# A change to a kernel

A Trainium2 kernel in raw Bass. Each change is traced through the code before it is run; then its result is given, and at the end why.

## The inputs

From the reference program:

~~~python
kernel_name = 'mk_gps_d2_gnn_r8_344d21'
~~~

The reference program's inputs, by name, type and shape:

~~~text
x: float32 [1250, 1024]
src: int32 [21250]
dst: int32 [21250]
L0_gnn_rms_w: float32 [1024]
L0_gnn_W_down: float32 [1024, 256]
L0_gnn_Wl: float32 [256, 256]
L0_gnn_Wr: float32 [256, 256]
L0_gnn_att: float32 [4, 64]
L0_gnn_W_up: float32 [256, 1024]
L0_mix_Wq: float32 [1024, 1024]
L0_mix_bq: float32 [1024]
L0_mix_Wk: float32 [1024, 1024]
L0_mix_bk: float32 [1024]
L0_mix_Wv: float32 [1024, 1024]
L0_mix_bv: float32 [1024]
L0_mix_Wo: float32 [1024, 1024]
L0_mix_bo: float32 [1024]
L0_ffn_gate_w: float32 [1024, 8]
L0_ffn_w1: float32 [8, 1024, 512]
L0_ffn_w2: float32 [8, 512, 1024]
L1_gnn_W_self0: float32 [1024, 1024]
L1_gnn_W_neigh0: float32 [1024, 1024]
L1_gnn_b0: float32 [1024]
L1_gnn_W_self1: float32 [1024, 1024]
L1_gnn_W_neigh1: float32 [1024, 1024]
L1_gnn_b1: float32 [1024]
L1_mix_w_qkv: float32 [1024, 3072]
L1_mix_w_o: float32 [1024, 1024]
L1_ffn_Wg: float32 [1024, 8]
L1_ffn_W1: float32 [8, 1024, 256]
L1_ffn_W2: float32 [8, 256, 1024]
~~~

## The kernel

This version passes the check below. Parts that the changes do not touch are left out, as marked.

~~~python
import math
import concourse.bass as bass
from concourse import mybir
from contextlib import ExitStack
F32 = mybir.dt.float32
F32R = mybir.dt.float32r
BF16 = mybir.dt.bfloat16
F16 = mybir.dt.float16
I32 = mybir.dt.int32
U32 = mybir.dt.uint32
ALU = mybir.AluOpType
ACT = mybir.ActivationFunctionType
AX = mybir.AxisListType
N = 1250
D = 1024
P = 128
R = 125
T = N // R
# ... lines 19 to 22 left out
BANK = 512
# ... lines 24 to 28 left out
def move_rows(eng, to, from_, sem):
    for a, b in SPREAD:
        eng.dma_start(to[a:b], from_[a:b]).then_inc(sem, 16)
class Link:
    def __init__(self, eng, sem, base=0):
        self.eng, self.sem, self.base, self.count = eng, sem, base, 0
    def __call__(self, ins):
        self.count += 1
        ins.then_inc(self.sem, 1)
        self.eng.wait_ge(self.sem, self.base + self.count)
class Phase:
# ... lines 40 to 48 left out
    def sb(self, name, shape, dt):
        return self.ctx.enter_context(self.nc.sbuf_tensor(f"{self.name}_{name}", shape, dt))
    def ps(self, name, shape, dt=F32):
        return self.ctx.enter_context(self.nc.psum_tensor(f"{self.name}_{name}", shape, dt))
    def sem(self, name):
        self.held.append(self.nc.alloc_semaphore(f"{self.name}_{name}"))
        return self.held[-1]
    def sems(self, name, n):
        return [self.sem(f"{name}{i}") for i in range(n)]
# ... lines 58 to 68 left out
class Fill:
    def __init__(self, ph, scores):
        self.hole = ph.sb("hole", [R, HOLE], F32)
        self.s_fill = ph.sem("filled")
# ... lines 73 to 75 left out
        self.count = LANDED * len(self.left)
# ... lines 77 to 80 left out
def norm_phase(nc, name, src, act_hi, act_lo, ident, dst=None, rms=None, normalize=True, load=None, counts=None):
    with Phase(nc, name) as ph:
# ... lines 83 to 91 left out
        s_x = ph.sems("x_in", 2)
        s_var, s_dev, s_y = ph.sem("var"), ph.sem("dev"), ph.sem("y")
        s_tr, s_hi, s_lo = ph.sem("tr"), ph.sem("hi"), ph.sem("lo")
        s_out = ph.sems("out", 2)
        s_link, s_sq, s_rms, s_rdev = ph.sem("link"), ph.sem("sq"), ph.sem("rms"), ph.sem("rdev")
        rows = src.rearrange("(t p) c -> t p c", p=R)
        out_rows = dst.rearrange("(t p) c -> t p c", p=R) if dst is not None else None
        with nc.Block() as block:
            @block.sync
            def _(sp):
                if counts is not None:
                    counts.load(sp)
                if dst is not None:
                    for h in range(2):
                        sp.sem_inc(s_out[h], LANDED)
                def rows_in(t):
                    if t >= 2:
                        sp.wait_ge(s_x[t % 2], LANDED * (t // 2))
# ... lines 110 to 131 left out
            def _(dve):
                if counts is not None:
                    counts.vector(dve)
                def statistics(i, link):
                    for h in range(2):
                        dve.wait_ge(s_x[h], LANDED * i + LANDED)
# ... lines 138 to 145 left out
                def normal(i, link):
# ... lines 147 to 151 left out
                    for h in range(2):
# ... lines 153 to 157 left out
                        dve.tensor_scalar(y[:, h, :], x[:, bass.ds(2 * i + h, 1), :].rearrange("p t c -> p (t c)"), mv[:, h, 0:1], rstd[:, h:h + 1],
                                          ALU.subtract, ALU.mult).then_inc(s_y, 1)
                def remainder(i):
                    for h in range(2):
                        dve.wait_ge(s_hi, 2 * i + h + 1)
                        for b in range(2):
                            cols = slice(4 * b, 4 * b + 4)
                            at = bass.ds(2 * R * i + R * h, R)
# ... lines 166 to 169 left out
                dve.sem_inc(s_lo, 2)
# ... lines 171 to 183 left out
                if rms is not None:
                    dve.wait_ge(s_sq, T + 2)
                    dve.tensor_scalar(rms[:, :], sumsq[:, :], 1.0 / D, 1e-6, ALU.mult, ALU.add).then_inc(s_rms, 1)
                    dve.wait_ge(s_rdev, 1)
                    dve.reciprocal(rms[:, :], sumsq[:, :]).then_inc(s_rms, 1)
                    dve.wait_ge(s_rms, 2)
            @block.scalar
            def _(act):
                act.sem_inc(s_sq, 2)
                with act.Fori(0, T // 2) as i:
# ... lines 194 to 196 left out
                    for h in range(2):
                        if rms is not None:
                            act.wait_ge(s_y, 2 * i + h + 1)
                            act.wait_ge(s_sq, 2 * i + h + 2)
                            act.activation(square[:, :], y[:, h, :], ACT.Square,
                                           accum_out=sumsq[:, bass.ds(2 * i + h, 1)]).then_inc(s_sq, 1)
# ... lines 203 to 207 left out
                if rms is not None:
                    act.wait_ge(s_rms, 1)
                    act.activation(sumsq[:, :], rms[:, :], ACT.Sqrt).then_inc(s_rdev, 1)
            @block.tensor
            def _(pe):
                def pair(i):
                    for h in range(2):
                        if normalize:
                            pe.wait_ge(s_y, 2 * i + h + 1)
                        else:
                            pe.wait_ge(s_x[h], LANDED * i + LANDED)
# ... lines 219 to 224 left out
                if counts is not None:
                    counts.tensor(pe)
                pe.sem_inc(s_tr, 2)
                if normalize:
                    with pe.Fori(0, T // 2) as i:
                        pair(i)
                else:
                    for i in range(T // 2):
                        pair(i)
HID = 256
HEADS = 4
HD = HID // HEADS
EDGES = 21250
ET = EDGES // R
# ... lines 239 to 245 stand in the diff
MIX_END = COUNT_BATCHES + SLAB_BATCHES * (D // (2 * HD))
# ... lines 247 to 252 stand in the diff
    return pe.matmul(out, lhs[1], rhs[0], start=False, stop=last)
class GatWeights:
    def __init__(self, ph, rms_w, w_down, wl, wr, att):
        self.sources = rms_w, w_down, wl, wr, att
# ... lines 257 to 263 stand in the diff
        sp.dma_start(self.wd[:, :, :], w_down.rearrange("(k p) n -> p k n", p=P)).then_inc(self.s_w, 16)
        sp.dma_start(self.gain[:, :], rms_w.rearrange("(k p) -> p k", p=P),
# ... lines 266 to 272 stand in the diff
        s_w, s_wlr, s_att = weights.s_w, weights.s_wlr, weights.s_att
# ... lines 274 to 283 stand in the diff
        s_xm, s_xo, s_st = ph.sem("xm"), ph.sem("xo"), ph.sems("st", 2)
        units = [(m, c) for m in range(KH) for c in range(len(CHUNKS))]
        with nc.Block() as block:
            @block.sync
            def _(sp):
                fill.issue(sp, 10)
# ... lines 290 to 296 stand in the diff
            def _(dve):
                dve.wait_ge(s_w, 32)
                for k in range(KD):
                    dve.tensor_scalar(wd[:, k, :], wd[:, k, :], gain[:, k:k + 1], None, ALU.mult).then_inc(s_gain, 1)
                dve.wait_ge(s_whi, 1)
                dve.tensor_tensor(wd_lo[:, :, :], wd[:, :, :], wd_hi[:, :, :].bitcast(F32), ALU.subtract) \
                   .then_inc(s_wlo, 1)
# ... lines 304 to 328 stand in the diff
                    act.activation(d_hi[:, m, o:o + n], bank[u % 4][:, 0:n], ACT.Copy).then_inc(s_hi, 1)
                for t in range(T):
                    act.wait_ge(s_xm, t + 1)
# ... lines 332 to 338 stand in the diff
                for u, (m, c) in enumerate(units):
                    o, n = CHUNKS[c]
                    if u >= 4:
                        pe.wait_ge(s_lo, u - 3)
                    for k in range(KD):
                        w = slice(m * P, (m + 1) * P)
                        ins = mm3(pe, bank[u % 4][:, 0:n], (wd_hi[:, k, w], wd_lo[:, k, w]),
                                  (act_hi[:, k, o:o + n], act_lo[:, k, o:o + n]), k == 0, k == KD - 1)
# ... lines 347 to 356 stand in the diff
                    ins.then_inc(s_xm, 1)
class Edges:
    def __init__(self, ph, src, dst, att, xl, xr, scores, loops):
# ... lines 360 to 433 stand in the diff
        self.u = first if g is None else 0
    def left(self):
        return self.u < BATCHES
    def step(self):
        e, dve, u = self.edges, self.dve, self.u
# ... lines 439 to 455 stand in the diff
LAID = GROUPS * HOTS_DEEP // 2
class Counts:
    def __init__(self, ph, src, dst, ident, edges, fill):
        self.src, self.dst, self.ident, self.edges, self.fill = src, dst, ident, edges, fill
        self.rows_i = ph.sb("rows_i", [PAIRS, 2, 2 * R], I32)
        self.rows = ph.sb("rows", [PAIRS, 2, 2 * R], F32)
        self.ends = ph.sb("ends", [R, 2, 2, 2 * PAIRS], F32)
        self.local = ph.sb("local", [R, T, 2, 2 * PAIRS], F32)
        self.lim = ph.sb("lim", [PAIRS, 2], F32)
        self.lim_diag = ph.sb("lim_diag", [PAIRS, 2, PAIRS], F32)
        self.ones = ph.sb("ones", [PAIRS, T], F32)
        self.first = ph.sb("first", [T, 2], F32)
        self.tile_i = ph.sb("tile_i", [T, 1], I32)
        self.group_i = ph.sb("group_i", [T, GROUPS, HOTS_DEEP // 2], I32)
        self.group = ph.sb("group", [T, GROUPS, HOTS_DEEP // 2], F32)
        self.out_of = ph.sb("out_of", [T, 2, PAIRS], F32)
        self.before = ph.sb("before", [T, T], F32)
        self.span = ph.sb("span", [T, 4], F32)
        self.span_i = ph.sb("span_i", [T, 4], I32)
        self.node_i = ph.sb("node_i", [R, N], I32)
# ... lines 476 to 479 left out
        self.s_iota, self.s_link, self.s_lim, self.s_pl = ph.sem("iota"), ph.sem("link"), ph.sem("lim"), ph.sem("pl")
# ... lines 481 to 498 left out
        first, group, local = self.first, self.group, self.local
        link = Link(dve, self.s_link)
# ... lines 501 to 539 left out
        pm, rows, ones, span, before = self.pm, self.rows, self.ones, self.span, self.before
# ... lines 541 to 558 left out
def count_phase(nc, ident, at, deg_inv, heavy, counts, edges):
    spans, node, local, ends, nil, pm = counts.spans, counts.node, counts.local, counts.ends, counts.nil, counts.pm
    TURN = HOTS_DEEP
    with Phase(nc, "count") as ph:
# ... lines 563 to 569 left out
        pa = ph.ps("pa", [R, 3, BANK])
        pt = ph.ps("pt", [R, 3, BANK])
        s_hot, s_used, s_a, s_cp = ph.sem("hot"), ph.sem("used"), ph.sem("a"), ph.sem("cp")
        s_at, s_sb, s_st, s_link = ph.sem("at"), ph.sem("sb"), ph.sem("st"), ph.sem("link")
        with nc.Block() as block:
            @block.sync
            def _(sp):
                counts.fill.issue(sp, len(counts.fill.left))
                for t in range(T):
                    sp.wait_ge(s_sb, t + 1)
                    move_rows(sp, at[t], a_tr, s_st)
                sp.wait_ge(s_st, LANDED * T)
            @block.gpsimd
            def _(pool):
                edges.gpsimd(pool, 0, COUNT_BATCHES)
            @block.vector
            def _(dve):
# ... lines 587 to 593 stand in the diff
                    with dve.Fori(0, num) as i:
                        for j in range(TURN):
                            q = (lo + i) * (TURN // 2) + j // 2
                            dve.wait_ge(s_used, TURN * (base + i) + j + 1)
                            dve.tensor_scalar(hot_d[:, j, :], node[:, 0:R], local[:, t, j % 2, bass.ds(q, 1)], None,
                                              ALU.is_equal)
                            dve.tensor_scalar(hot_s[:, j, :], node[:, :], ends[:, 0, j % 2, bass.ds(q, 1)], None,
                                              ALU.is_equal).then_inc(s_hot, 1)
                    while todo.u < COUNT_BATCHES * t // (T - 1):
                        todo.step()
                dve.wait_ge(s_cp, T)
                link(dve.tensor_reduce(deg_inv[:, :], deg[:, :, :], AX.X, ALU.add))
                link(dve.tensor_reduce(over[:, :], deg_inv[:, :], AX.X, ALU.max))
# ... lines 607 to 612 left out
            def _(act):
                for t in range(T + 1):
# ... lines 615 to 621 left out
                    if t:
                        act.wait_ge(s_at, t)
                        if t >= 2:
                            act.wait_ge(s_st, LANDED * (t - 1))
# ... lines 626 to 631 left out
            def _(pe):
                pe.sem_inc(s_used, TURN)
# ... lines 634 to 643 left out
                for t in range(T):
                    lo, num, base = spans(pe, t)
# ... lines 646 to 664 left out
def gat_phase(nc, scores, at, xl, ident, w_up, bias, part, dst):
    with Phase(nc, "gat") as ph:
        sc = ph.sb("sc", [R, DEEP, N, HEADS], F32)
        cnt = ph.sb("cnt", [R, DEEP, T, R], F32)
        rows_x = ph.sb("rows_x", [R, T, HID], F32)
# ... lines 670 to 675 left out
        gat = [ph.sb(f"gat_{s}", [P, KH, R], F32R) for s in ("hi", "lo")]
        raw = ph.sb("raw", [P, KH, D], F32)
        up = [ph.sb(f"up_{s}", [P, KH, D], F32R) for s in ("hi", "lo")]
# ... lines 679 to 684 left out
        s_x, s_one = ph.sem("x"), ph.sem("one")
        s_sc, s_cnt, s_loop, s_top = ph.sems("sc", DEEP), ph.sems("cnt", DEEP), ph.sem("loop"), ph.sem("top")
        s_p, s_pt, s_w, s_o = ph.sem("p"), ph.sem("pt"), ph.sem("w"), ph.sem("o")
        s_res, s_rt, s_hi, s_lo, s_link = ph.sem("res"), ph.sem("rt"), ph.sem("hi"), ph.sem("lo"), ph.sem("link")
        s_raw, s_uhi, s_ulo, s_bias = ph.sem("raw"), ph.sem("uhi"), ph.sem("ulo"), ph.sem("bias")
        s_rows, s_biased, s_up, s_add, s_st = ph.sems("rows", DEEP), ph.sem("biased"), ph.sem("up"), ph.sem("add"), ph.sems("st", DEEP)
# ... lines 691 to 695 left out
        def every_tile(eng, tile):
            tile(0, 0, 1, first=True)
            with eng.Fori(0, (T - 2) // DEEP) as i:
                for u in range(DEEP):
                    tile(DEEP * i + u + 1, (u + 1) % DEEP, i + (u + 2) // DEEP + 1)
            tile(T - 1, (T - 1) % DEEP, None, last=True)
        with nc.Block() as block:
            @block.sync
            def _(sp):
                def tile(t):
                    if t >= DEEP:
                        sp.wait_ge(s_p, at_head(t - DEEP + 1, 0))
                        sp.wait_ge(s_w, at_head(t - DEEP + 1, 0))
                    move_rows(sp, sc[:, t % DEEP, :, :].rearrange("p s h -> p (s h)"), scored[t], s_sc[t % DEEP])
                    move_rows(sp, cnt[:, t % DEEP, :, :], at[t], s_cnt[t % DEEP])
                def rows(t):
                    if t >= DEEP:
                        sp.wait_ge(s_st[t % DEEP], LANDED * (t // DEEP))
                    move_rows(sp, rows_sb[:, t % DEEP, :], part[t * R:(t + 1) * R, :], s_rows[t % DEEP])
                def store(t):
# ... lines 716 to 722 stand in the diff
                rows(0)
                for t in range(2, DEEP):
                    tile(t)
                for t in range(1, DEEP):
                    rows(t)
                for t in range(T):
                    if t + DEEP < T:
                        tile(t + DEEP)
                    store(t)
                    if t + DEEP < T:
                        rows(t + DEEP)
                for s in range(DEEP):
                    sp.wait_ge(s_st[s], LANDED * ((T - 1 - s) // DEEP + 1))
            @block.gpsimd
            def _(pool):
                pool.memset(vals[:, :, :, HD:XW], 1.0).then_inc(s_one, 1)
                pool.wait_ge(s_x, LANDED)
                for k in range(T):
                    pool.tensor_copy(vals[:, k, :, 0:HD], rows_x[:, k, :].rearrange("p (h d) -> p h d", h=HEADS)).then_inc(s_one, 1)
# ... lines 742 to 752 left out
            def _(dve):
                def maximum(t, h, a, turn, early=False):
                    if a == 0:
                        dve.wait_ge(s_sc[h], LANDED * turn)
                        if not early:
                            dve.wait_ge(s_p, at_head(t - 1, 0))
                    dve.tensor_reduce(top[:, h, a:a + 1], sc[:, h, :, a], AX.X, ALU.max, negate=True).then_inc(s_top, 1)
                def loop_counts(t, h, turn):
                    dve.wait_ge(s_cnt[h], LANDED * turn)
                    diag = cnt[:, h, bass.ds(t, 1), :].rearrange("p b r -> p (b r)")
                    dve.tensor_tensor(diag, diag, ident[0:R, 0:R], ALU.add).then_inc(s_loop, 1)
# ... lines 764 to 775 left out
                def quotient(t, h):
                    link = Link(dve, s_link, 2 * t)
                    dve.wait_ge(s_o, at_head(t, HEADS))
# ... lines 779 to 786 left out
                def rest(t):
                    dve.wait_ge(s_hi, t + 1)
                    dve.tensor_tensor(gat[1][:, :, :], turned, gat[0][:, :, :].bitcast(F32), ALU.subtract).then_inc(s_lo, 1)
# ... lines 790 to 819 left out
            def _(act):
                def exp(t, h, a, first=False):
# ... lines 822 to 824 left out
                    act.activation(prob[:, a % 2, :], sc[:, h, :, a], ACT.Exp, bias=top[:, h, a:a + 1]).then_inc(s_p, 1)
                def rounded(t):
                    act.wait_ge(s_rt, t + 2)
                    act.activation(gat[0][:, :, :], turned, ACT.Copy).then_inc(s_hi, 1)
                def hold(t, c):
                    act.wait_ge(s_up, 2 * t + c + 1)
                    act.wait_ge(s_add, 2 * t + c + 1)
                    act.activation(held[:, c, :], pr[0:R, :], ACT.Copy).then_inc(s_held, 1)
                def tile(t, h, loads, first=False, last=False):
# ... lines 834 to 840 left out
                    if first:
                        act.wait_ge(s_raw, 16)
                        act.activation(up[0][:, :, :], raw[:, :, :], ACT.Copy).then_inc(s_uhi, 1)
# ... lines 844 to 849 left out
                act.sem_inc(s_add, 2)
# ... lines 851 to 857 left out
            def _(pe):
# ... lines 859 to 866 left out
                def gather(t, a, first=False):
                    pe.wait_ge(s_w, at_head(t, a + 1))
                    if a == 0 and not first:
                        pe.wait_ge(s_res, t)
                    for b in range(T):
                        ins = pe.matmul(po[:, a * XW:(a + 1) * XW], wgt[:, a, b, :], vals[:, b, a, :],
                                        start=b == 0, stop=b == T - 1)
                    ins.then_inc(s_o, 1)
# ... lines 875 to 907 left out
                pe.sem_inc(s_rt, 1)
# ... lines 909 to 917 left out
NC = len(CHUNKS)
# ... lines 919 to 921 left out
def mix_phase(nc, name, act_hi, act_lo, wq, wk, wv, biases, sum_eps, flip, ident, mixt, den_f, output, edges=None):
# ... lines 923 to 930 left out
    with Phase(nc, name) as ph:
        raw = ph.sb("raw", [P, 3 * D], F32)
        w_kv = [ph.sb(f"wkv_{s}", [P, KD, 2 * PAIR], F32R) for s in ("hi", "lo")]
        w_q = [ph.sb(f"wq_{s}", [P, KD, PAIR], F32R) for s in ("hi", "lo")]
        kv = [ph.sb(f"kv_{s}", [R, T, W3], F32R) for s in ("hi", "lo")]
        q = [ph.sb(f"q_{s}", [P, N], F32R) for s in ("hi", "lo")]
# ... lines 937 to 941 left out
        sums = [ph.sb(f"sums_{s}", [P, PAIR + MHEADS], F32R) for s in ("hi", "lo")]
# ... lines 943 to 948 left out
        bank = [ph.ps(f"bank{b}", [P, BANK]) for b in range(4)]
# ... lines 950 to 956 left out
        s_st, s_nil, s_one, s_zero = ph.sems("st", NC), ph.sem("nil"), ph.sem("one"), ph.sem("zero")
# ... lines 958 to 987 left out
        with nc.Block() as block:
# ... lines 989 to 1037 left out
            def _(dve):
# ... lines 1039 to 1095 left out
                def weights(count, c, b):
                    dve.wait_ge(s_whi, count)
                    hi, lo = w_part(c)
# ... lines 1099 to 1128 left out
                at = {}
# ... lines 1130 to 1132 left out
                at = banks(steps)
                with dve.Fori(0, SLABS - 1) as g:
                    slab(g, steps)
                at = banks(last_steps)
# ... lines 1137 to 1143 left out
            def _(act):
# ... lines 1145 to 1211 left out
                at = {}
                for c in range(WCHUNKS):
                    weights(c + 1, c, c % 4)
                at = banks(steps)
                with act.Fori(0, SLABS - 1) as g:
                    slab(g, steps)
                at = banks(last_steps)
# ... lines 1219 to 1308 left out
def output_phase(nc, name, act_hi, act_lo, mixt, den_f, output, ident, resid, dst, edges=None):
    WC = 4
    DEEP = 4
    HALF = T // 2
    flip, raw, s_raw = output.flip, output.raw, output.s_raw
    with Phase(nc, name) as ph:
        part = ph.sb("part", [P, DEEP, N], F32)
        z_f = ph.sb("z_f", [MHEADS, N], F32)
        z = [ph.sb(f"z_{s}", [MHEADS, N], F32R) for s in ("hi", "lo")]
        head_f = ph.sb("head_f", [MHEADS, D], F32)
        head = ph.sb("head", [MHEADS, D], F32R)
        w = [[ph.sb(f"w{h}_{s}", [P, KD, SLAB], F32R) for s in ("hi", "lo")] for h in range(2)]
        res = ph.sb("res", [R, 2, T, SLAB], F32)
        nil = ph.sb("nil", [P, BANK], BF16)
        bank = [ph.ps(f"bank{b}", [P, BANK]) for b in range(HALF)]
# ... lines 1324 to 1328 left out
        s_res, s_mm, s_out, s_st = ph.sems("res", 2), ph.sem("mm"), ph.sem("out"), ph.sems("st", 2)
# ... lines 1330 to 1340 left out
        with nc.Block() as block:
# ... lines 1342 to 1460 left out
            def _(pe):
                def transpose(g, c):
# ... lines 1463 to 1469 left out
                    for k in range(4):
                        at = i * D + (4 * half + k) * P
# ... lines 1472 to 1533 left out
BLOCKS = N // P + E_N
# ... lines 1535 to 1549 left out
def gate_steps(ph, nc, ident):
# ... lines 1551 to 1554 left out
    score = ph.sb("score_t", [2 * E_N, N], F32)
    wide_ps = ph.ps("wide", [2 * E_N, NC, BANK])
    ps = ph.ps("gates", [R, T, 2 * E_N])
    whole = ph.sb("whole", [R, 2, T, E_N], I32)
    rest = ph.sb("rest", [R, T, E_N], F32)
    poly = ph.sb("poly", [R, T, E_N], F32)
    s_g, s_ghi, s_glo, s_mm = ph.sem("g_in"), ph.sem("g_hi"), ph.sem("g_lo"), ph.sem("g_mm")
# ... lines 1562 to 1583 left out
        link = Link(dve, s_l)
# ... lines 1585 to 1641 left out
    s_l, s_picked = ph.sem("s_link"), ph.sem("picked")
# ... lines 1643 to 1683 left out
        link = Link(dve, s_l, 4 * STEPS)
# ... lines 1685 to 1712 left out
def choose_phase(nc, act_hi, act_lo, gate_w, ident, chosen, share, weights):
    with Phase(nc, "choose") as ph:
        prob, s_prob, _, g_sync, g_scalar, g_tensor, g_vector = gate_steps(ph, nc, ident)
        picked, before, p_pool, p_tensor, p_vector = pick_steps(ph, nc, prob, s_prob, CAP0)
# ... lines 1717 to 1724 left out
        slot = ph.sb("slot", [R, CAP0], F16)
# ... lines 1726 to 1731 left out
        s_hot, s_used, s_got, s_link = ph.sem("hot"), ph.sem("used"), ph.sem("got"), ph.sem("link")
# ... lines 1733 to 1800 left out
def expert_phase(nc, y, chosen, share, weights, ident, dst):
    with Phase(nc, "expert") as ph:
        rows = ph.sb("rows", [CAPR, 2, LIST, D], F32)
        x = [ph.sb(f"x_{s}", [P, KD, CAP0], F32R) for s in ("hi", "lo")]
        hid_f = ph.sb("hid_f", [P, 2, CAP0], F32)
        hid = [ph.sb(f"hid_{s}", [P, KH0, CAP0], F32R) for s in ("hi", "lo")]
        raw, s_raw = weights.raw, weights.s_raw
        a = [ph.sb(f"w1_{s}", [P, KD, H0], F32R) for s in ("hi", "lo")]
        b = [ph.sb(f"w2_{s}", [P, KH0, D], F32R) for s in ("hi", "lo")]
# ... lines 1810 to 1816 left out
        s_o, s_out, s_add, s_turn = ph.sem("o"), ph.sem("out"), ph.sem("add"), ph.sem("turn")
# ... lines 1818 to 1820 left out
        with nc.Block() as block:
# ... lines 1822 to 1829 left out
            def _(pool):
                def nodes(e, j):
                    return bass.IndirectOffsetOnAxis(ap=chosen[:, j, e:e + 1].bitcast(U32), axis=0)
                def gather(e):
                    for j in range(LIST):
                        pool.indirect_dma_start(rows[:, e % 2, j, :], None, y, nodes(e, j)).then_inc(s_rows[e % 2], 16)
# ... lines 1836 to 1967 left out
        self.raw, self.both = raw, (w_neigh, w_self)
        self.s_raw = ph.sem(name)
    def load(self, sp, s=0):
        cols = slice(s // 2 * SLAB, (s // 2 + 1) * SLAB)
        sp.dma_start(self.raw[:, :, :], self.both[s % 2][:, cols].rearrange("(k p) n -> p k n", p=P)).then_inc(self.s_raw, 16)
def sage_phase(nc, name, act_hi, act_lo, at, deg_inv, heavy, slabs, bias, resid, dst):
    with Phase(nc, name) as ph:
        cnt = ph.sb("cnt", [R, T, T, R], F32R)
        raw, s_raw = slabs.raw, slabs.s_raw
        w = [[ph.sb(f"w{c}_{s}", [P, KD, SLAB], F32R) for s in ("hi", "lo")] for c in "ns"]
        whole = ph.sb("whole", [R, T, R], F32)
        low = ph.sb("low", [R, T, R], F32R)
        z = [ph.sb(f"z_{s}", [R, T, SLAB], F32R) for s in ("hi", "lo")]
        add = ph.sb("add", [R, 2, SLAB], F32)
# ... lines 1982 to 1989 left out
        s_add, s_sum, s_own, s_agg = ph.sems("add", 2), ph.sem("sum"), ph.sem("own"), ph.sem("agg")
        s_part, s_tot, s_out, s_st = ph.sem("part"), ph.sem("tot"), ph.sem("out"), ph.sems("st", 2)
        s_whole, s_low, s_round = ph.sem("whole"), ph.sem("low"), ph.sem("round")
# ... lines 1993 to 2161 left out
def assign_phase(nc, act_hi, act_lo, gate_w, ident, slots, plan):
    with Phase(nc, "assign") as ph:
# ... lines 2164 to 2166 left out
        score = ph.sb("score", [R, T, E_N], F32)
# ... lines 2168 to 2171 left out
        first = ph.sb("first", [R, T], F32)
# ... lines 2173 to 2176 left out
        before = ph.sb("before", [E_N, E_N], F32)
# ... lines 2178 to 2180 left out
        slot = ph.sb("slot", [R, T], I32)
        node = ph.sb("node", [R, T], I32)
        row = ph.sb("row", [R, T, 2], F32)
# ... lines 2184 to 2187 left out
        ps = ph.ps("ps", [R, BANK])
        pe_of = ph.ps("pe_of", [1, BANK])
        s_tr, s_link, s_hot = (ph.sem(x) for x in ("tr", "link", "hot"))
        s_iota, s_const, s_size, s_start = (ph.sem(x) for x in ("iota", "const", "size", "start"))
        s_val, s_slot, s_ends, s_ex, s_row = (ph.sem(x) for x in ("val", "slot", "ends", "ex", "row"))
        s_free, s_fill, s_put, s_done, s_none = (ph.sem(x) for x in ("free", "fill", "put", "done", "none"))
# ... lines 2194 to 2285 left out
def block_phase(nc, y, x, slots, plan, w1, w2, ident, dst):
    DEEP = 4
    with Phase(nc, "block") as ph:
        now = ph.sb("now", [P, BLOCKS, 2], F32)
# ... lines 2290 to 2292 left out
        t_ = [ph.sb(f"t_{s}", [P, 2, KD, P], F32R) for s in ("hi", "lo")]
        act_f = ph.sb("act_f", [P, 2, H1], F32)
        hid = [ph.sb(f"hid_{s}", [P, 2, KH1, P], F32R) for s in ("hi", "lo")]
        raw = ph.sb("raw", [P, 2, 2, KD * H1], F32)
        w = [ph.sb(f"w_{s}", [P, 2, 2, KD * H1], F32R) for s in ("hi", "lo")]
# ... lines 2298 to 2301 left out
        s_now, s_rows, s_keep = ph.sem("now"), ph.sems("rows", DEEP), ph.sems("keep", DEEP)
        s_raw, s_whi, s_wlo = ph.sems("raw", 2), ph.sems("whi", 2), ph.sems("wlo", 2)
# ... lines 2304 to 2306 left out
        s_o, s_out, s_st = ph.sem("o"), ph.sem("out"), ph.sems("st", 2)
# ... lines 2308 to 2311 left out
        with nc.Block() as block:
            @block.sync
            def _(sp):
                sp.dma_start(now[:, :, :], slots.rearrange("(b p) c -> p b c", p=P)).then_inc(s_now, 16)
                def load(n, so_far):
                    e = sp.value_load(plan[0:1, 0, n:n + 1], min_val=0, max_val=E_N - 1)
                    slot = sp.value_load(plan[0:1, 3, n:n + 1], min_val=0, max_val=1)
                    for j, (m, width) in enumerate(((w1, H1), (w2, D))):
                        sp.wait_ge(s_raw[j], 16 * so_far)
                        sp.wait_ge(s_wlo[j], so_far)
                        sp.dma_start(raw[:, bass.ds(slot, 1), j, :].rearrange("p s (k n) -> p (s k) n", n=width),
                                     m[bass.ds(e, 1)].rearrange("e (k p) n -> p (e k) n", p=P)).then_inc(s_raw[j], 16)
                for j in range(2):
                    sp.sem_inc(s_raw[j], 16)
                    sp.sem_inc(s_wlo[j], 2)
# ... lines 2327 to 2333 left out
            def _(pool):
                def offset(n):
                    return bass.IndirectOffsetOnAxis(ap=now[:, n, 0:1].bitcast(U32), axis=0)
                def gather(n):
                    h = n % DEEP
                    if n >= DEEP:
                        pool.wait_ge(s_tr, n - DEEP + 1)
                        pool.wait_ge(s_out, n - DEEP + 1)
                    for buf, src, sem in ((rows, y, s_rows[h]), (keep, x, s_keep[h])):
                        pool.indirect_dma_start(buf[:, h, :], None, src, offset(n), bounds_check=N - 1,
                                                oob_is_err=False).then_inc(sem, 16)
                for buf in (rows, keep):
                    pool.memset(buf[:, :, :], 0.0).then_inc(s_zero, 1)
                pool.wait_ge(s_zero, 2)
                pool.wait_ge(s_now, 16)
                for n in range(DEEP - 1):
                    gather(n)
                for n in range(BLOCKS):
# ... lines 2352 to 2354 left out
                    pool.indirect_dma_start(dst, offset(n), out[:, n % 2, :], None, bounds_check=N - 1,
                                            oob_is_err=False).then_inc(s_st[n % 2], 16)
                pool.wait_ge(s_st[0], 16 * ((BLOCKS + 1) // 2))
                pool.wait_ge(s_st[1], 16 * (BLOCKS // 2))
            @block.scalar
            def _(act):
                plans = {}
                def weights(n, j):
# ... lines 2363 to 2365 left out
                    slot = bass.ds(so_far % 2, 1)
                    with act.If(other == 1):
# ... lines 2368 to 2370 left out
                        act.activation(w[0][:, slot, j, :].rearrange("p s n -> p (s n)"),
                                       raw[:, slot, j, :].rearrange("p s n -> p (s n)"), ACT.Copy).then_inc(s_whi[j], 1)
# ... lines 2373 to 2387 left out
                for n in range(BLOCKS):
                    act.wait_ge(s_ht, n + 1)
                    act.activation(hid[0][:, n % 2, :, :], pht[:, :, :], ACT.Copy).then_inc(s_hhi, 1)
# ... lines 2391 to 2399 left out
            def _(dve):
                plans = {}
                def weights(n, j):
# ... lines 2403 to 2405 left out
                    slot = bass.ds(so_far % 2, 1)
                    with dve.If(other == 1):
                        dve.wait_ge(s_whi[j], so_far)
                        lo, whole, hi = (v[:, slot, j, :].rearrange("p s n -> p (s n)") for v in (w[1], raw, w[0]))
                        dve.tensor_tensor(lo, whole, hi.bitcast(F32), ALU.subtract).then_inc(s_wlo[j], 1)
# ... lines 2411 to 2421 left out
                dve.wait_ge(s_now, 16)
                for n in range(BLOCKS):
# ... lines 2424 to 2435 left out
                    if n >= 2:
                        dve.wait_ge(s_st[h], 16 * (n // 2))
# ... lines 2438 to 2443 left out
            def _(pe):
# ... lines 2445 to 2472 left out
                for n in range(BLOCKS):
# ... lines 2474 to 2487 left out
                        pe.wait_ge(s_out, n - 1)
                    for c in range(2):
                        for k in range(KH1):
                            ins = mm3(pe, po[h][:, c, :], [v[:, h, k, :] for v in hid],
                                      [v[:, k, c * BANK:(c + 1) * BANK] for v in b], k == 0, k == KH1 - 1)
                    ins.then_inc(s_o, 1)
def gps_kernel(nc, x, src, dst, rms_w, w_down, wl, wr, att, w_up, wq, bq, wk, bk, wv, bv, wo, bo,
               gate0_w, w1_0, w2_0, w_self0, w_neigh0, b0, w_self1, w_neigh1, b1, w_qkv, w_o,
               gate1_w, w1_1, w2_1, out):
# ... lines 2497 to 2503 stand in the diff
    hidden, resid, part = (dram(x, (N, D)) for x in ("hidden", "resid", "part"))
    slots = dram("slots", (BLOCKS * P, 2))
    with Phase(nc, "all") as keep:
        ident = keep.sb("ident", [P, P], F32)
        deg_inv = keep.sb("deg_inv", [R, T], F32)
        heavy = keep.sb("heavy", [1, 1], I32)
        plan = keep.sb("plan", [1, 4, BLOCKS], I32)
        def activations(ph):
            return [ph.sb(f"act_{s}", [P, KD, N], F32R) for s in ("hi", "lo")]
        with Phase(nc, "ffn0") as ffn0:
            chosen = ffn0.sb("chosen", [CAPR, LIST, E_N], I32)
            share = ffn0.sb("share", [CAPR, LIST, E_N], F32)
            with Phase(nc, "layer0") as layer:
                act = activations(layer)
                loops = layer.sb("loops", [R, T, HEADS], F32)
                with Phase(nc, "edge") as edge:
                    edges = Edges(edge, src, dst, att, xl, xr, scores, loops)
                    with Phase(nc, "targets") as targets:
                        edges.fill = fill = Fill(targets, scores)
                        counts = Counts(targets, src, dst, ident, edges, fill)
                        with Phase(nc, "front") as front:
                            rms = front.sb("rms", [R, T], F32)
# ... lines 2526 to 2583 left out
~~~

## The check

Each version is built for the chip and then run in the instruction-level simulator with its race detector on. The run must end, and the outputs must be finite and agree with the reference within bounds. A version can fail by a data race, a semaphore race, a deadlock, NaN or inf, wrong values, a read of memory that it has not written, or a refusal by the build. The simulator fills memory that was never written with NaN and refuses most reads of bytes that still belong to an earlier tile.

## Change 1, to the kernel above

~~~diff
--- before.py
+++ after.py
@@ -239,7 +239,8 @@
 EB = 2
 BATCHES = ET // EB
 RING = 3
-AHEAD = 3
+AHEAD = 2
+LAG = 8
 COUNT_BATCHES = 6 * RING
 DEEP = 4
 SLAB_BATCHES = 2 * RING
@@ -247,6 +248,8 @@
 PAIRS = ET // 2
 KH = HID // P
 XW = HD + 2
+ROW = HID + HEADS
+SLOPE = 0.2
 def mm3(pe, out, lhs, rhs, first, last):
     pe.matmul(out, lhs[0], rhs[0], start=first, stop=False)
     pe.matmul(out, lhs[0], rhs[1], start=False, stop=False)
@@ -257,7 +260,7 @@
         self.wd = ph.sb("wd", [P, KD, HID], F32)
         self.gain = ph.sb("gain", [P, KD], F32)
         self.wlr = ph.sb("wlr", [P, KH, 2 * HID], F32)
-        self.attb = ph.sb("attb", [R, HID], F32)
+        self.attb = ph.sb("attb", [P, HID], F32)
         self.s_w, self.s_wlr, self.s_att = ph.sem("w"), ph.sem("wlr"), ph.sem("att")
     def load(self, sp):
         rms_w, w_down, wl, wr, att = self.sources
@@ -266,7 +269,7 @@
                      allow_slow_non_contiguous=True).then_inc(self.s_w, 16)
         for j, w in enumerate((wl, wr)):
             sp.dma_start(self.wlr[:, :, j * HID:(j + 1) * HID], w.rearrange("(k p) n -> p k n", p=P)).then_inc(self.s_wlr, 16)
-        sp.dma_start(self.attb[:, :], att.rearrange("(o h) d -> o (h d)", o=1).to_broadcast([R, HID])).then_inc(self.s_att, 16)
+        sp.dma_start(self.attb[:, :], att.rearrange("(o h) d -> o (h d)", o=1).to_broadcast([P, HID])).then_inc(self.s_att, 16)
 def gat_project_phase(nc, act_hi, act_lo, rms, weights, xl, xr, loops, fill):
     with Phase(nc, "proj") as ph:
         wd, gain, wlr, attb = weights.wd, weights.gain, weights.wlr, weights.attb
@@ -274,10 +277,15 @@
         wd_hi, wd_lo = (ph.sb(f"wd_{s}", [P, KD, HID], F32R) for s in ("hi", "lo"))
         wlr_hi, wlr_lo = (ph.sb(f"wlr_{s}", [P, KH, 2 * HID], F32R) for s in ("hi", "lo"))
         d_hi, d_lo = (ph.sb(f"down_{s}", [P, KH, N], F32R) for s in ("hi", "lo"))
-        out = ph.sb("out", [R, 2, 2 * HID], F32)
-        self_ = ph.sb("self", [R, HID], F32)
+        out = ph.sb("out", [R, 2, 2, ROW], F32)
+        self_ = ph.sb("self", [R, ROW], F32)
+        slope = ph.sb("slope", [P, KH, 2 * HID], F32)
+        lin = ph.sb("lin", [P, KH, 2 * HEADS], F32)
+        lin_hi, lin_lo = (ph.sb(f"lin_{s}", [P, KH, 2 * HEADS], F32R) for s in ("hi", "lo"))
         s_link = ph.sem("link")
         bank = [ph.ps(f"bank{b}", [P, BANK]) for b in range(4)]
+        plin = [ph.ps(f"plin{i}", [R, BANK]) for i in range(2)]
+        s_lin, s_lhi, s_llo = ph.sem("lin"), ph.sem("lhi"), ph.sem("llo")
         s_gain = ph.sem("scaled")
         s_whi, s_wlo = ph.sem("whi"), ph.sem("wlo")
         s_mm, s_hi, s_lo = ph.sem("mm"), ph.sem("hi"), ph.sem("lo")
@@ -290,7 +298,7 @@
                 for t in range(T):
                     sp.wait_ge(s_xo, t + 1)
                     for j, x in enumerate((xl, xr)):
-                        move_rows(sp, x[t * R:(t + 1) * R, :], out[:, t % 2, j * HID:(j + 1) * HID], s_st[t % 2])
+                        move_rows(sp, x[t * R:(t + 1) * R, :], out[:, t % 2, j, :], s_st[t % 2])
                 for h in range(2):
                     sp.wait_ge(s_st[h], LANDED * T)
             @block.vector
@@ -304,25 +312,40 @@
                 dve.wait_ge(s_whi, 2)
                 dve.tensor_tensor(wlr_lo[:, :, :], wlr[:, :, :], wlr_hi[:, :, :].bitcast(F32), ALU.subtract) \
                    .then_inc(s_wlo, 1)
+                dve.wait_ge(s_att, 16)
+                dve.tensor_tensor(slope[:, :, :].rearrange("p k (j n) -> p (k j) n", j=2),
+                                  wlr[:, :, :].rearrange("p k (j n) -> p (k j) n", j=2),
+                                  attb[:, :].unsqueeze(1).to_broadcast([P, 2 * KH, HID]), ALU.mult).then_inc(s_lin, 1)
+                dve.wait_ge(s_lin, 1)
+                dve.tensor_reduce(lin[:, :, :], slope[:, :, :].rearrange("p k (h d) -> p k h d", d=HD), AX.X, ALU.add) \
+                   .then_inc(s_lin, 1)
+                dve.wait_ge(s_lin, 2)
+                dve.tensor_scalar(lin[:, :, :], lin[:, :, :], SLOPE, None, ALU.mult).then_inc(s_lin, 1)
+                dve.tensor_scalar(attb[:, :], attb[:, :], 1.0 - SLOPE, None, ALU.mult).then_inc(s_lin, 1)
+                dve.wait_ge(s_lhi, 1)
+                dve.tensor_tensor(lin_lo[:, :, :], lin[:, :, :], lin_hi[:, :, :].bitcast(F32), ALU.subtract) \
+                   .then_inc(s_llo, 1)
+                dve.wait_ge(s_lin, 4)
                 for u, (m, c) in enumerate(units):
                     o, n = CHUNKS[c]
                     dve.wait_ge(s_hi, u + 1)
                     dve.tensor_tensor(d_lo[:, m, o:o + n], bank[u % 4][:, 0:n], d_hi[:, m, o:o + n].bitcast(F32),
                                       ALU.subtract).then_inc(s_lo, 1)
                 link = Link(dve, s_link)
-                dve.wait_ge(s_att, 16)
                 for t in range(T):
                     dve.wait_ge(s_xo, t + 1)
-                    link(dve.tensor_tensor(self_[:, :], out[:, t % 2, 0:HID], out[:, t % 2, HID:], ALU.add))
-                    link(dve.scalar_tensor_tensor(self_[:, :], self_[:, :], 0.2, self_[:, :], ALU.mult, ALU.max))
-                    link(dve.tensor_tensor(self_[:, :], self_[:, :], attb[:, :], ALU.mult))
-                    link(dve.tensor_reduce(loops[:, t, :], self_[:, :].rearrange("p (a d) -> p a d", a=HEADS), AX.X, ALU.add))
+                    link(dve.tensor_tensor(self_[:, :], out[:, t % 2, 0, :], out[:, t % 2, 1, :], ALU.add))
+                    link(dve.scalar_tensor_tensor(self_[:, 0:HID], self_[:, 0:HID], 0.0, attb[0:R, :], ALU.max, ALU.mult))
+                    link(dve.tensor_reduce(loops[:, t, :], self_[:, 0:HID].rearrange("p (a d) -> p a d", a=HEADS), AX.X, ALU.add))
+                    link(dve.tensor_tensor(loops[:, t, :], loops[:, t, :], self_[:, HID:], ALU.add))
             @block.scalar
             def _(act):
                 act.wait_ge(s_gain, KD)
                 act.activation(wd_hi[:, :, :], wd[:, :, :], ACT.Copy).then_inc(s_whi, 1)
                 act.wait_ge(s_wlr, 32)
                 act.activation(wlr_hi[:, :, :], wlr[:, :, :], ACT.Copy).then_inc(s_whi, 1)
+                act.wait_ge(s_lin, 3)
+                act.activation(lin_hi[:, :, :], lin[:, :, :], ACT.Copy).then_inc(s_lhi, 1)
                 for u, (m, c) in enumerate(units):
                     o, n = CHUNKS[c]
                     act.wait_ge(s_mm, u + 1)
@@ -332,7 +355,10 @@
                     if t >= 2:
                         act.wait_ge(s_st[t % 2], 2 * LANDED * (t // 2))
                         act.wait_ge(s_link, 4 * (t - 1))
-                    act.activation(out[:, t % 2, :], bank[t % 4][0:R, :], ACT.Copy, scale=rms[:, t:t + 1]).then_inc(s_xo, 1)
+                    act.activation(out[:, t % 2, :, HID:], plin[t % 2][:, 0:2 * HEADS].rearrange("p (j h) -> p j h", j=2), ACT.Copy,
+                                   scale=rms[:, t:t + 1])
+                    act.activation(out[:, t % 2, :, 0:HID], bank[t % 4][0:R, :].rearrange("p (j n) -> p j n", j=2), ACT.Copy,
+                                   scale=rms[:, t:t + 1]).then_inc(s_xo, 1)
             @block.tensor
             def _(pe):
                 pe.wait_ge(s_wlo, 1)
@@ -347,10 +373,14 @@
                     ins.then_inc(s_mm, 1)
                 pe.wait_ge(s_wlo, 2)
                 pe.wait_ge(s_lo, len(units))
+                pe.wait_ge(s_llo, 1)
                 for t in range(T):
-                    if t >= 4:
-                        pe.wait_ge(s_xo, t - 3)
+                    if t >= 2:
+                        pe.wait_ge(s_xo, t - 1)
                     n = slice(t * R, (t + 1) * R)
+                    for k in range(KH):
+                        mm3(pe, plin[t % 2][:, 0:2 * HEADS], (d_hi[:, k, n], d_lo[:, k, n]), (lin_hi[:, k, :], lin_lo[:, k, :]),
+                            k == 0, k == KH - 1)
                     for k in range(KH):
                         ins = mm3(pe, bank[t % 4][0:R, :], (d_hi[:, k, n], d_lo[:, k, n]),
                                   (wlr_hi[:, k, :], wlr_lo[:, k, :]), k == 0, k == KH - 1)
@@ -360,74 +390,71 @@
         self.src, self.dst, self.att, self.xl, self.xr = src, dst, att, xl, xr
         self.scores, self.loops, self.fill = scores, loops, None
         self.idx = ph.sb("idx", [R, 3, ET], I32)
-        self.idf = ph.sb("idf", [R, 2, ET], F32)
-        self.now = ph.sb("now", [R, 2 * RING, 3, EB], I32)
-        self.gl = ph.sb("gl", [R, RING, EB, HID], F32)
-        self.gr = ph.sb("gr", [R, RING, EB, HID], F32)
+        self.gl = ph.sb("gl", [R, RING, EB, ROW], F32)
+        self.gr = ph.sb("gr", [R, RING, EB, ROW], F32)
         self.attb = ph.sb("attb", [R, HID], F32)
-        self.e = ph.sb("e", [R, RING, EB, HEADS], F32)
-        self.s_idx, self.s_att = ph.sem("idx"), ph.sem("att")
-        self.s_now, self.s_e, self.s_sc = ph.sem("now"), ph.sem("e"), ph.sem("sc")
-        self.s_g, self.s_link, self.s_turn = ph.sems("g", RING), ph.sem("link"), ph.sem("turn")
-    def stored(self, b, j=0):
-        return 16 * (T + 1) + 16 * (EB * b + j)
+        self.e = ph.sb("e", [R, ET, HEADS], F32)
+        self.s_idx, self.s_att, self.s_cell = ph.sem("idx"), ph.sem("att"), ph.sem("cell")
+        self.s_e, self.s_sc = ph.sem("e"), ph.sem("sc")
+        self.s_g, self.s_link = ph.sems("g", RING), ph.sem("link")
     def sync(self, sp):
         for j, a in enumerate((self.src, self.dst)):
             sp.dma_start(self.idx[:, j, :], a.rearrange("(p k) -> p k", p=R)).then_inc(self.s_idx, 16)
         sp.dma_start(self.attb[:, :], self.att.rearrange("(o h) d -> o (h d)", o=1).to_broadcast([R, HID])) \
           .then_inc(self.s_att, 16)
-    def columns(self, dve, b, slot):
-        dve.tensor_copy(self.now[:, slot, :, :], self.idx[:, :, bass.ds(b * EB, EB)]).then_inc(self.s_now, 1)
     def vector(self, dve):
-        idx, idf = self.idx, self.idf
+        idx, idf = self.idx, self.e[:, :, :].rearrange("p k h -> p (k h)")[:, 0:2 * ET].rearrange("p (j k) -> p j k", j=2)
         link = Link(dve, self.s_link)
         dve.wait_ge(self.s_idx, 32)
         dve.tensor_copy(idf[:, 0, :], idx[:, 0, :])
         link(dve.tensor_copy(idf[:, 1, :], idx[:, 1, :]))
         link(dve.scalar_tensor_tensor(idf[:, 1, :], idf[:, 1, :], float(N), idf[:, 0, :], ALU.mult, ALU.add))
-        link(dve.tensor_copy(idx[:, 2, :], idf[:, 1, :]))
-        for b in range(AHEAD):
-            self.columns(dve, b, b)
+        dve.tensor_copy(idx[:, 2, :], idf[:, 1, :]).then_inc(self.s_cell, 1)
+        dve.wait_ge(self.s_att, 16)
+        link(dve.tensor_scalar(self.attb[:, :], self.attb[:, :], 1.0 - SLOPE, None, ALU.mult))
+        dve.wait_ge(self.s_cell, 1)
     def turns(self, dve, first, g=None):
         return EdgeTurns(self, dve, first, g)
-    def gather(self, pool, b, slot, wide_slot, j):
-        for buf, x, row in ((self.gl, self.xl, 0), (self.gr, self.xr, 1)):
-            pool.indirect_dma_start(buf[:, slot, j, :], None, x, bass.IndirectOffsetOnAxis(
-                ap=self.now[:, wide_slot, row, j:j + 1].bitcast(U32), axis=0)).then_inc(self.s_g[slot], 16)
+    def at(self, j, k):
+        return bass.IndirectOffsetOnAxis(ap=self.idx[:, j, k:k + 1].bitcast(U32), axis=0)
+    def gather(self, pool, b):
+        slot = b % RING
+        if b >= RING:
+            pool.wait_ge(self.s_e, b - RING + 1)
+        for j in range(EB):
+            for row, (buf, x) in enumerate(((self.gl, self.xl), (self.gr, self.xr))):
+                pool.indirect_dma_start(buf[:, slot, j, :], None, x, self.at(row, EB * b + j)).then_inc(self.s_g[slot], 16)
+    def scatter(self, pool, b):
+        pool.wait_ge(self.s_e, b + 1)
+        for k in range(EB * b, EB * b + EB):
+            pool.wait_ge(self.s_sc, 16 * (T + 1) + 16 * k)
+            pool.indirect_dma_start(self.scores, self.at(2, k), self.e[:, k, :], None).then_inc(self.s_sc, 16)
+    def diagonal(self, pool):
+        pool.wait_ge(self.fill.s_fill, self.fill.count)
+        flat = self.scores.rearrange("s h -> (s h)")
+        diag = flat[0:(N * N - 1) * HEADS].rearrange("(i x) -> i x", x=(N + 1) * HEADS)
+        for t in range(T):
+            n = min(R, N - 1 - t * R)
+            pool.dma_start(diag[t * R:t * R + n, 0:HEADS], self.loops[0:n, t, :]).then_inc(self.s_sc, 16)
+        pool.dma_start(self.scores[N * N - 1:N * N, :], self.loops[R - 1:R, T - 1, :]).then_inc(self.s_sc, 16)
+    def written(self, b):
+        return max(0, b + 1 - max(1, LAG - max(0, b - COUNT_BATCHES)))
     def gpsimd(self, pool, first, end):
-        def batch(b, u, last=False):
-            if not last:
-                pool.wait_ge(self.s_now, b + 3)
-            pool.wait_ge(self.s_e, b + 1)
-            for j in range(EB):
-                pool.wait_ge(self.s_sc, self.stored(b, j))
-                pool.sem_inc(self.s_turn, 1)
-                pool.indirect_dma_start(self.scores, bass.IndirectOffsetOnAxis(
-                    ap=self.now[:, u % (2 * RING), 2, j:j + 1].bitcast(U32), axis=0),
-                    self.e[:, u % RING, j, :], None).then_inc(self.s_sc, 16)
-                if not last:
-                    self.gather(pool, b + 2, (u + 2) % RING, (u + 2) % (2 * RING), j)
         if first == 0:
-            pool.sem_inc(self.s_turn, EB * RING)
-            for b in range(2):
-                pool.wait_ge(self.s_now, b + 1)
-                for j in range(EB):
-                    self.gather(pool, b, b, b, j)
-            pool.wait_ge(self.fill.s_fill, self.fill.count)
-            flat = self.scores.rearrange("s h -> (s h)")
-            diag = flat[0:(N * N - 1) * HEADS].rearrange("(i x) -> i x", x=(N + 1) * HEADS)
-            for t in range(T):
-                n = min(R, N - 1 - t * R)
-                pool.dma_start(diag[t * R:t * R + n, 0:HEADS], self.loops[0:n, t, :]).then_inc(self.s_sc, 16)
-            pool.dma_start(self.scores[N * N - 1:N * N, :], self.loops[R - 1:R, T - 1, :]).then_inc(self.s_sc, 16)
-        whole = (min(end, BATCHES - 2) - first) // (2 * RING)
-        with pool.Fori(0, whole) as i:
-            for u in range(2 * RING):
-                batch(2 * RING * i + first + u, u)
-        for b in range(first + 2 * RING * whole, end):
-            batch(b, b, last=b + 2 >= BATCHES)
+            pool.wait_ge(self.s_cell, 1)
+            for b in range(AHEAD):
+                self.gather(pool, b)
+        for b in range(first, end):
+            if b + AHEAD < BATCHES:
+                self.gather(pool, b + AHEAD)
+            for done in range(self.written(b - 1) if b else 0, self.written(b)):
+                if done == 0:
+                    self.diagonal(pool)
+                self.scatter(pool, done)
         if end == BATCHES:
-            pool.wait_ge(self.s_sc, self.stored(end))
+            for done in range(self.written(end - 1), end):
+                self.scatter(pool, done)
+            pool.wait_ge(self.s_sc, 16 * (T + 1) + 16 * ET)
 class EdgeTurns:
     def __init__(self, edges, dve, first, g):
         self.edges, self.dve, self.first, self.g = edges, dve, first, g
@@ -439,17 +466,15 @@
         b = u if self.g is None else self.first + self.g * SLAB_BATCHES + u
         slot = u % RING
         link = Link(dve, e.s_link, 3 * b + 3)
-        dve.wait_ge(e.s_turn, EB * RING + EB * (b - RING + 1) + 1)
-        if self.g is not None or u + AHEAD < BATCHES:
-            e.columns(dve, b + AHEAD, (u + AHEAD) % (2 * RING))
         gl, gr = e.gl[:, slot, :, :], e.gr[:, slot, :, :]
+        score = e.e[:, bass.ds(b * EB, EB), :]
         turn = b // RING if self.g is None else self.first // RING + self.g * (SLAB_BATCHES // RING) + u // RING
         dve.wait_ge(e.s_g[slot], 32 * EB * (turn + 1))
         link(dve.tensor_tensor(gl, gl, gr, ALU.add))
-        link(dve.scalar_tensor_tensor(gl, gl, 0.2, gl, ALU.mult, ALU.max))
-        link(dve.tensor_tensor(gl, gl, e.attb[:, :].unsqueeze(1).to_broadcast([R, EB, HID]), ALU.mult))
-        dve.tensor_reduce(e.e[:, slot, :, :], gl.rearrange("p t (a d) -> p t a d", a=HEADS), AX.X, ALU.add) \
-           .then_inc(e.s_e, 1)
+        link(dve.scalar_tensor_tensor(gl[:, :, 0:HID], gl[:, :, 0:HID], 0.0,
+                                      e.attb[:, :].unsqueeze(1).to_broadcast([R, EB, HID]), ALU.max, ALU.mult))
+        link(dve.tensor_reduce(score, gl[:, :, 0:HID].rearrange("p t (a d) -> p t a d", a=HEADS), AX.X, ALU.add))
+        dve.tensor_tensor(score, score, gl[:, :, HID:], ALU.add).then_inc(e.s_e, 1)
         self.u += 1
 HOTS_DEEP = 4
 GROUPS = (2 * PAIRS + HOTS_DEEP - 1) // HOTS_DEEP
@@ -587,7 +612,6 @@
                 link = Link(dve, s_link)
                 dve.wait_ge(counts.s_span, 1)
                 dve.wait_ge(counts.s_local, T)
-                dve.wait_ge(edges.s_att, 16)
                 todo = edges.turns(dve, 0)
                 for t in range(T):
                     lo, num, base = spans(dve, t)
@@ -716,7 +740,7 @@
                     sp.wait_ge(s_add, 2 * t + 4)
                     move_rows(sp, dst[t * R:(t + 1) * R, :], rows_sb[:, t % DEEP, :], s_st[t % DEEP])
                 tile(0)
-                move_rows(sp, rows_x, xl.rearrange("(t p) c -> p t c", p=R), s_x)
+                move_rows(sp, rows_x, xl.rearrange("(t p) c -> p t c", p=R)[:, :, 0:HID], s_x)
                 sp.dma_start(raw[:, :, :], w_up.rearrange("(k p) n -> p k n", p=P)).then_inc(s_raw, 16)
                 tile(1)
                 move_rows(sp, bb, bias.rearrange("(o n) -> o n", o=1).to_broadcast([R, D]), s_bias)
@@ -2497,7 +2521,7 @@
     def dram(name, shape):
         return nc.dram_tensor(name, shape, F32, kind="Internal").ap()
     scores, at = dram("scores", (N * N, HEADS)), dram("at", (T, R, T, R))
-    xl, xr = dram("xl", (N, HID)), dram("xr", (N, HID))
+    xl, xr = dram("xl", (N, ROW)), dram("xr", (N, ROW))
     mixt = [dram(f"mixt{i}", (D, N)) for i in range(2)]
     xs = [dram(f"x{i}", (N, D)) for i in range(2)]
     y = [dram(f"y{i}", (N, D)) for i in range(2)]
~~~

### Trace

1. Hunks in order.
- Constants: `AHEAD = 2`, `LAG = 8`, `ROW = 260`, `SLOPE = 0.2`.
- `GatWeights.attb` grows from R to P partitions, and its broadcast DMA with it.
- Projection phase: `out` becomes `[R,2,2,260]`, `self_` `[R,260]`; new `slope`, `lin`, `lin_hi`, `lin_lo`, two PSUM tensors `plin`, semaphores `s_lin`, `s_lhi`, `s_llo`; the store, DVE, ACT and PE streams change.
- `Edges`: `idf`, `now`, `columns`, `stored`, `s_turn` go; `e` becomes `[R,170,4]`; `s_cell` is new; gather, scatter and diagonal are separate and unrolled.
- `EdgeTurns.step`: new arithmetic, no `s_turn` wait.
- The count phase loses its `s_att` wait; the `rows_x` load takes columns 0:256; `xl`, `xr` are 260 wide.

2. Algebra. leaky(v) = 0.2v + 0.8·max(v,0). `lin` is 0.2 times the per-head sum of att·w, and both `attb` copies are scaled by `1.0 - SLOPE`. `slope` reads `wlr` as [128,4,256] against `attb` broadcast over 2·KH = 4. The reduce over d=64 leaves 8 columns per k, ordered (j,h), and ACT unpacks them as "(j h)". `scale=rms` multiplies both parts, which is right because `lin` is linear in the row. The values agree with the old formula.

3. Is `lin` ordered on DVE? `slope` reads `wlr` after `wait_ge(s_whi, 2)`, which ACT gave after `s_wlr` 32, and `attb` after `s_att` 16. The reduce waits `s_lin` 1, the scale waits 2. The scale increments to 3, the `attb` scale to 4. ACT waits 3, writes `lin_hi`, raises `s_lhi`; DVE waits that before `lin_lo`, so its own scale is complete by way of ACT. `wait_ge(s_lin, 4)` precedes the use of `attb`. No cycle: ACT needs only DVE's third increment, which comes before DVE's wait.

4. PSUM. `bank` takes 4 banks and `plin` 2, six in all. Could `targets`, still open, hold too many? `count_phase` allocates `pa` and `pt`, three banks each, while `counts` is also alive, so whatever `targets` holds leaves room for six. No bank shortage here.

5. PE tile loop. t=0 and t=1 do not wait on `s_xo`; t=2 waits `s_xo` 1; t=9 waits 8. At t=2 `plin[0]` is rewritten after ACT finished tile 0. `bank[t % 4]` has the looser need t-3, covered by t-1. Does `s_xo` cover the `plin` read, which carries no increment? It is the ACT instruction just before the one with `.then_inc(s_xo, 1)`; the Trainium skill states ScalarE's queue is strict FIFO and that PE matmuls complete in program order, so `s_xm` after the `bank` group covers the `plin` group too. PE meanwhile writes other banks than ACT reads. Each `plin` accumulation group is alone in its bank, with start at k=0. Unit reads of `bank` end before `wait_ge(s_lo, len(units))`. Output 8 fp32 columns, operands both F32R, PE to PSUM: legal.

6. `out` reuse. DVE does four links per tile (add, max·mult, reduce, add), so `act.wait_ge(s_link, 4 * (t - 1))` still means tiles through t-2. SP's two stores per tile match `2 * LANDED * (t // 2)`. `loops` is added in place after a linked reduce, and `self_[:, HID:]` was written by the first linked add.

7. `Edges.vector`. `idf` now lies over `e`: 680 floats, 340 used. The link count is 3 (copy, multiply-add, attb), matching `3 * b + 3` in `step`. The cell copy raises `s_cell`; DVE waits it at the end, before any `step` can overwrite the alias, and Pool waits it before the first gather. `attb` is waited through `s_att` here, which replaces the removed wait in the count phase.

8. Gathers. AHEAD 2, RING 3. Pool gathers 0 and 1 first. At b=0 gather(2) has no wait; at b=1 gather(3) waits `s_e` 1, so batch 0 has left slot 0; at b=82 gather(84) waits 82. Each slot gains 4·16 = 64 per batch and DVE waits `32 * EB * (turn + 1)` = 64(turn+1). Can increments of a later batch meet an earlier wait? No: the next gather into the slot waits for `s_e`, raised after DVE passed its wait. The `s_e` instruction is also the last reader of `gl`.

9. Scatters. `written`: b=7 gives 0, b=8 gives 1, b=17 gives 10, b=18 gives 11, b=19 gives 13, b=25 gives 25, b=65 gives 65, b=84 gives 84. Each phase resumes at `written(b - 1)`, so 18 resumes at 10 and 66 at 65; the last loop does batch 84. Every batch is scattered once. `diagonal` runs at b=8, inside the count phase, after waiting `fill.count`; SP issues the remaining fill at the top of that phase without needing Pool. Scatter k=0 waits 176 = 16·11, all diagonal DMAs; k waits 176+16k, so the scatters are serial. The final wait, 176+16·170, matches.

10. Does removing `s_turn` expose `e`? It kept DVE off the `e` ring and `now` slots. `e` now has one cell per edge, so nothing is overwritten before its scatter reads it, and `scatter` waits `s_e` b+1. The `now` columns are replaced by `idx`, which stays unchanged after `s_cell`. DVE never waits on a scatter, and Pool's deepest wait at batch b is for `s_e` b once the lag is 1; DVE reaches that with gathers through b-1 already issued. No cycle.

11. `step` links: add, max·mult, reduce, three in all; the last add raises `s_e`. `score` is written by a linked reduce before being read. `gl[:, :, HID:]` comes from the full-width add. The gather fills all 260 columns of each `ROW`, which the projection stores wholly. Operands start at partition 0, in SBUF.

12. Space. The edge phase gains 2720+192-1360-144-96 = 1312 bytes per partition; the projection gains about 4.4 KiB, mostly `slope`. `HOLE` and several tensors are left out, so the total cannot be formed. Whether left-out lines still name `idf` or `now` cannot be seen.

13. Weighing. No printed line yields a race, a cycle or a wrong value. The riskiest new access is the ring-free `e` over the `idf` alias, closed by `dve.wait_ge(self.s_cell, 1)` together with `pool.wait_ge(self.s_e, b + 1)`. What remains is unseen space. The forecast is a pass.

Verdict before the run: it passes the check (chance of passing: 80 in 100).

### Result

The version passed the check. It also gave the right result on a Trainium2 chip.

## Why change 1 passed

A near version failed with a data race:

~~~text
PsumBankConflict: PSUM bank conflict (core 0): Activation READ(proj_plin) and the earlier PE WRITE(proj_plin) both use PSUM bank 6, partitions 0-31, and nothing orders them: the earlier instruction is PE instruction #261 and engine Activation is only synchronized with PE instructions through #243.
Prior Instruction I-981 :  PE Matmult out=[dt.float32@proj_plin_set+16:[[80, 125], [1, 8]]] in=[dt.float32r@proj_lin_hi_set+8:[[16, 128], [1, 8]], dt.float32r@proj_down_lo_set+1500:[[2500, 128], [1, 125]]] start_tensor_calc=False stop_tensor_calc=True tile_size=(128, 128) tile_position=(0, 0) 
[cut]
~~~

From that version to this one:

~~~diff
--- before.py
+++ after.py
@@ -285,5 +285,5 @@
         s_link = ph.sem("link")
         bank = [ph.ps(f"bank{b}", [P, BANK]) for b in range(4)]
-        plin = ph.ps("plin", [R, T, 2 * HEADS])
+        plin = [ph.ps(f"plin{i}", [R, BANK]) for i in range(2)]
         s_lin, s_lhi, s_llo = ph.sem("lin"), ph.sem("lhi"), ph.sem("llo")
         s_gain = ph.sem("scaled")
@@ -356,5 +356,5 @@
                         act.wait_ge(s_st[t % 2], 2 * LANDED * (t // 2))
                         act.wait_ge(s_link, 4 * (t - 1))
-                    act.activation(out[:, t % 2, :, HID:], plin[:, t, :].rearrange("p (j h) -> p j h", j=2), ACT.Copy,
+                    act.activation(out[:, t % 2, :, HID:], plin[t % 2][:, 0:2 * HEADS].rearrange("p (j h) -> p j h", j=2), ACT.Copy,
                                    scale=rms[:, t:t + 1])
                     act.activation(out[:, t % 2, :, 0:HID], bank[t % 4][0:R, :].rearrange("p (j n) -> p j n", j=2), ACT.Copy,
@@ -376,9 +376,9 @@
                 pe.wait_ge(s_llo, 1)
                 for t in range(T):
-                    if t >= 4:
-                        pe.wait_ge(s_xo, t - 3)
+                    if t >= 2:
+                        pe.wait_ge(s_xo, t - 1)
                     n = slice(t * R, (t + 1) * R)
                     for k in range(KH):
-                        mm3(pe, plin[:, t, :], (d_hi[:, k, n], d_lo[:, k, n]), (lin_hi[:, k, :], lin_lo[:, k, :]),
+                        mm3(pe, plin[t % 2][:, 0:2 * HEADS], (d_hi[:, k, n], d_lo[:, k, n]), (lin_hi[:, k, :], lin_lo[:, k, :]),
                             k == 0, k == KH - 1)
                     for k in range(KH):
~~~

The easiest place to break was the pair of new PSUM reads and writes in the projection's tile loop. ACT's read of `plin` carries no increment of its own, and PE runs ahead of ACT.

In the near version `plin` was one tensor `[R, T, 2 * HEADS]`: 10 × 8 fp32 = 320 bytes per partition, so all ten tiles shared one bank, and PE waited only from t = 4. The message names a PE write at `proj_plin_set+16`, which is tile 2 at 8 columns per tile, with `proj_down_lo_set+1500` = 1250 + 250 (k = 1, t = 2). Each tile takes 12 matmuls, so synchronization through #243 likely means ACT was reading tile 0. The columns were disjoint, yet the bank and quadrant were the same.

The deciding rule is the Trainium skill's: two engines may not touch one PSUM bank × quadrant at once, whatever the columns; the message says the same.

Here `plin[t % 2]` alternates two one-bank tensors, and `pe.wait_ge(s_xo, t - 1)` holds tile t until ACT has finished tile t - 2. While ACT may still read tile t - 1, PE writes the other `plin` and another `bank`. The `s_xo` increment sits on the activation right after the `plin` read, so it covers that read on ACT's in-order queue.

The trace in hindsight. Step 5 decided it: it runs t = 2 against `s_xo` 1 and t = 9 against 8, and asks whether `s_xo` covers the `plin` read. Both counts recompute.

One figure is off: step 12's "about 4.4 KiB" is 64 + 16 + 4096 + 64 + 128 = 4368 bytes, nearer 4.3 KiB; its 1312 bytes for the edge phase is right.

Step 4 leaned on left-out lines, since neither the call of the projection phase nor the PSUM held by `targets` is printed. Step 12 left the space total and any leftover use of `idf` or `now` open. The passing build settles these doubts for this version.

To carry over. When a change packs several tiles' small PSUM results beside a loop in which PE runs ahead of ACT, check the bank of each tile against the wait that lets PE advance; disjoint columns in one bank × quadrant do not separate the engines.
